# A change to a kernel

A Trainium2 kernel in raw Bass. Each change is traced through the code before it is run; then its result is given, and at the end why.

## The inputs

From the reference program:

~~~python
kernel_name = 'mk_conv_seq_d2_conv_nchw32_r4_f5168c'
~~~

The reference program's inputs, by name, type and shape:

~~~text
x: float32 [16, 32, 32, 32]
L0_conv_w1: float32 [32, 32, 3, 3]
L0_conv_b1: float32 [32]
L0_conv_w2: float32 [32, 64, 3, 3]
L0_conv_b2: float32 [32]
L0_conv_w3: float32 [32, 96, 3, 3]
L0_conv_b3: float32 [32]
L0_conv_w4: float32 [32, 128, 3, 3]
L0_conv_b4: float32 [32]
L0_conv_w5: float32 [32, 160, 3, 3]
L0_conv_b5: float32 [32]
L0_conv_w6: float32 [32, 160, 3, 3]
L0_conv_b6: float32 [32]
L0_conv_H: float32 [32, 32]
L1_conv_w1: float32 [192, 32, 1, 1]
L1_conv_w2: float32 [192, 1, 3, 3]
L1_conv_w3: float32 [32, 192, 1, 1]
~~~

## The kernel

This version passes the check below. Parts that the changes do not touch are left out, as marked.

~~~python
import numpy as np
import concourse.bass as bass
from concourse import mybir
from contextlib import ExitStack
F32 = mybir.dt.float32
F32R = mybir.dt.float32r
F16 = mybir.dt.float16
BF16 = mybir.dt.bfloat16
ALU = mybir.AluOpType
ACT = mybir.ActivationFunctionType
AX = mybir.AxisListType
B, C, S = 16, 32, 32
PX = S * S
NP = 128
PAIRS = B // 2
BATCH = 4
NB = B // BATCH
PLANES = 192
NG = PLANES // C
NT = NG * NB
QMAX = 7.0
SMALL = 1e-8
MAGIC = 12582912.0
IN_BF16 = MAGIC + 0x4340
ZERO = 192.0
HALF = 512
GRANT = 4
MADE = 12
# ... lines 29 to 37 left out
CUT = 386
SLOT = 3 * CUT
assert SLOT >= BATCH * FIELD
W1 = NG * NP
W3 = 2 * W1
WX = W3 + NG * 16
W2 = WX + NG * 9
# ... lines 45 to 47 left out
def fields_phase(keep, batch, m, q):
    pi, pl = q // 2, q % 2
    two = keep.fields[32 * q:32 * q + 32, batch, FIELD * m:FIELD * (m + 2)]
# ... lines 51 to 53 left out
def dense_block(nc, block, semaphore, x_res, x_pads, x_mix, w_conv, bias, w_mix, h_cols, h_rows, b6, w_int, ident_in, keep):
    with ExitStack() as ctx:
        def sb(name, shape, dt=F32):
            return ctx.enter_context(nc.sbuf_tensor(name, shape, dt))
# ... lines 58 to 69 left out
        w2_sum = sb("w2_sum", [NP, NG])
# ... lines 71 to 83 left out
        sums_ps = ctx.enter_context(nc.psum_tensor("sums_ps", [NP, 4, HALF], F32))
# ... lines 85 to 106 left out
        s3_done, st_done, sum_done = sem("s3_done"), sem("st_done"), sem("sum_done")
# ... lines 108 to 112 left out
        def steps(eng, step):
# ... lines 114 to 116 left out
            with eng.Fori(0, 2) as k:
# ... lines 118 to 123 left out
        def conv_sums(s, u):
            return (mix_ps if is_first(s) else sums_ps)[:, 2 * u:2 * u + 2]
        def own_sum(s, u, f):
            return conv_sums(s, u)[64:NP, (f - 1) // 2, :]
        def side_sums(s, u, f):
            if f == 4:
                return conv_sums(s, u)[:, 0, :]
            return sums_ps[:, 2 * u + 1, :] if is_first(s) else mix_ps[:, u, :]
        def banks(p, u):
            return sums_ps if not u and is_before_last(p) else mix_ps
# ... lines 134 to 143 left out
        def mixed(p, u):
            at = 0 if is_before_last(p) else PX // 4 * u
            return banks(p, u)[0:96, :, at:at + PX // 4] if is_before_last(p) else mix_ps[0:96, :, at:at + PX // 4]
# ... lines 147 to 149 left out
        def _(sp):
# ... lines 151 to 178 left out
            sp.dma_start(bias_sb[:], bias).then_inc(c_in, 16)
# ... lines 180 to 186 left out
            def step(s, odd, batch):
# ... lines 188 to 214 left out
                sp.wait_ge(mx_done, p + GRANT)
# ... lines 216 to 218 left out
        def _(pool):
            nc.gpsimd.memset(keep.magic[:], IN_BF16).then_inc(keep.made, 1)
            nc.gpsimd.memset(keep.fields[:], 0.0).then_inc(fields_zeroed, 1)
            nc.gpsimd.memset(keep.minus_zero[:], -ZERO).then_inc(keep.made, 1)
            nc.gpsimd.memset(keep.zero_pt[:], ZERO).then_inc(keep.made, 1)
            nc.gpsimd.memset(keep.c2_most[:], 0.0).then_inc(keep.made, 1)
            pool.wait_ge(w_quantised, 1)
            w_q = keep.w_q
            for g in range(NG):
                pool.wait_ge(own_ready[1], (2 + g // 3) * 3 + 1)
                values = w_q[:, W3:WX].rearrange("p (g t) -> p g t", t=16)[:, g, :]
                nc.gpsimd.tensor_tensor(
                    out=keep.diag[:, g], in0=keep.blocks[:].unsqueeze(1).broadcast_to([NP, 16, C]),
                    in1=values.unsqueeze(2).broadcast_to([NP, 16, C]), op=ALU.mult).then_inc(keep.made, 1)
            w3 = w_q[:, W1:W3].rearrange("p (g m) -> p g m", m=NP)
            pool.wait_ge(own_ready[1], 4 * 3 + 1)
            for half in (0, 64):
                nc.gpsimd.tensor_copy(keep.w3_swap[:, :, half:half + 64], w3[:, :, 64 - half:NP - half])\
                    .then_inc(keep.made, 1)
        @block.scalar
        def _(act):
            def relu(s, f, u):
# ... lines 241 to 249 left out
                nc.scalar.activation(r[u][:], by_rows(conv_sums(s, u)[0:64, (f - 1) // 2, :]),
                                     ACT.Relu, bias=bias_sb[0:64, f - 1:f]).then_inc(relu_done[u], 1)
            def take_part(s, f, u):
# ... lines 253 to 261 left out
                nc.scalar.activation(part[u][:], by_rows(own_sum(s, u, f)),
                                     ACT.Identity, bias=bias_sb[64:NP, f - 1:f]).then_inc(part_out[u], 1)
            def high_2(s, u):
                act.wait_ge(added[u], s * 2 + 1)
                nc.scalar.activation(own(2, u, 0), part[u][:], ACT.Relu).then_inc(high2_done[u], 1)
# ... lines 267 to 271 left out
            def high_f(s, u):
# ... lines 273 to 277 left out
                nc.scalar.activation(F_hl[u][:, 0], F[u][:], ACT.Relu).then_inc(f_hi[u], 1)
            def high_4(s, u):
# ... lines 280 to 282 left out
                for h in range(2):
                    k = slice(32 * h, 32 * h + 32)
                    last = nc.scalar.activation(X4[u][k, h], part[u][k].rearrange("p a b l -> p (a b l)"), ACT.Relu)
                last.then_inc(x4_hi[u], 1)
            def copy_4(u):
                for h in range(2):
                    k = slice(32 * h, 32 * h + 32)
                    last = nc.scalar.activation(X4[u][64:96, h], part[u][k].rearrange("p a b l -> p (a b l)"),
                                                ACT.Relu)
                last.then_inc(x4_copied[u], 1)
            def take_mix(p, u, groups=range(8)):
                n = p * 2 + u
                act.wait_ge(s1_done, p + GRANT)
# ... lines 296 to 361 left out
            act.wait_ge(sum_done, 2 * PAIRS - 2)
            for q in range(4):
                nc.scalar.activation(fields_phase(keep, NB - 1, 0, q), values_phase(keep, NB - 1, 0, q), ACT.Copy)
            act.wait_ge(sum_done, 2 * PAIRS)
            for q in range(4):
                last = nc.scalar.activation(fields_phase(keep, NB - 1, 2, q), values_phase(keep, NB - 1, 2, q),
                                            ACT.Copy)
            last.then_inc(keep.last_fields, 1)
        @block.vector
        def _(dve):
            for free in (zt_done, st_done, mx_done):
                dve.sem_inc(free, GRANT)
# ... lines 374 to 381 left out
            def split_2(s, u):
                dve.wait_ge(high2_done[u], s + 1)
                for b in range(2):
                    last = nc.vector.scalar_tensor_tensor(
                        out=own(2, u, 1)[:, :, b, :], in0=part[u][:, :, b, :], scalar=0.0,
                        in1=own(2, u, 0)[:, :, b, :].bitcast(F32), op0=ALU.max, op1=ALU.subtract)
                last.then_inc(own_ready[u], 1)
# ... lines 389 to 410 left out
            def low_4(s, u):
                dve.wait_ge(x4_hi[u], s + 1)
                for h in range(2):
                    k, low = slice(32 * h, 32 * h + 32), slice(32 - 32 * h, 64 - 32 * h)
                    last = nc.vector.scalar_tensor_tensor(
                        out=X4[u][low, h], in0=part[u][k].rearrange("p a b l -> p (a b l)"), scalar=0.0,
                        in1=X4[u][k, h].bitcast(F32), op0=ALU.max, op1=ALU.subtract)
                last.then_inc(x4_lo[u], 1)
            def turn_s1(p, u):
                n = p * 2 + u
                dve.wait_ge(s1_done, p + (1 + GRANT + (u if is_before_last(p) else 0)))
                dve.wait_ge(s3_done, n + (GRANT - 1))
# ... lines 423 to 425 left out
            def turn_back(p, u):
                dve.wait_ge(s3_done, p * 2 + u + (1 + GRANT))
                nc.vector.transpose(
                    St[:, u].rearrange("p (l i) -> p l i", i=C),
                    banks(p, u)[:, 2 + u, 0:PX // 4].rearrange("p (o l) -> p l o", o=C)).then_inc(st_done, 1)
            def add_up(p, u, odd, batch):
                m, pair = 2 * (1 - odd) + u, 1 - odd
                if u == 0:
                    dve.wait_ge(c_in, 32)
                    dve.wait_ge(xb_in[pair], (batch + 1) * 16)
                dve.wait_ge(st_done, p * 2 + u + (1 + GRANT))
                st = St[:, u].rearrange("p (l pi i) -> p pi l i", l=PH // 2, pi=2)
                xt = xb[pair][:, u].rearrange("p (l pi i) -> p pi l i", l=PH // 2, pi=2)
                for pi in range(2):
                    for a in range(2):
                        k = slice(64 * a, 64 * a + 64)
                        last = nc.vector.scalar_tensor_tensor(
                            out=keep.values[64 * pi:64 * pi + 64, batch, m, PH // 2 * a:PH // 2 * (a + 1), :],
                            in0=st[k, pi], scalar=b6_sb[k], in1=xt[k, pi], op0=ALU.add, op1=ALU.add)
                last.then_inc(sum_done, 1)
            def largest(p, odd, batch):
                dve.wait_ge(sum_done, p * 2 + 2)
                m = 2 * (1 - odd)
                nc.vector.tensor_reduce(keep.mx[:, bass.ts(p, 1)], keep.values[:, batch, m:m + 2],
                                        AX.XYZ, ALU.max, apply_absolute_value=True).then_inc(mx_done, 1)
            def largest_last(u):
                dve.wait_ge(sum_done, 2 * PAIRS - 1 + u)
                nc.vector.tensor_reduce(keep.mx[:, PAIRS - 1 + u:PAIRS + u], keep.values[:, NB - 1, 2 + u],
                                        AX.XY, ALU.max, apply_absolute_value=True).then_inc(mx_done, 1)
# ... lines 455 to 459 left out
            def link(ins):
                done[0] += 1
                ins.then_inc(chain, 1)
                dve.wait_ge(chain, done[0])
            def weight_peaks():
                w = w_raw[:].rearrange("p n m -> p (n m)")
                dve.wait_ge(int_in, 16)
                nc.vector.tensor_reduce(stat[:, 0:1], w[:, 0:W1], AX.X, ALU.max, apply_absolute_value=True)
                nc.vector.tensor_reduce(stat[:, 1:2], w[:, WX:W2], AX.X, ALU.max, apply_absolute_value=True)
                nc.vector.tensor_reduce(stat[:, 2:3], w[:, W1:W3], AX.X, ALU.max, apply_absolute_value=True)\
                    .then_inc(stat_ready, 1)
            def top_weights():
                dve.wait_ge(stat_turned, 1)
                dve.wait_ge(id_in, 16)
                link(nc.vector.tensor_reduce(top[:], sums_ps[0:3, 1, 0:NP], AX.X, ALU.max))
                nc.vector.tensor_scalar(top_d[:], ident[0:3, 0:3], top[:], None, ALU.mult).then_inc(top_ready, 1)
            def weight_scales():
                dve.wait_ge(spread, 1)
                link(nc.vector.tensor_scalar(keep.w_scale[:], sums_ps[:, 3, HALF - 3:HALF], 1.0 / QMAX, SMALL,
# ... lines 479 to 481 left out
            def quantise_weights():
                w = w_raw[:].rearrange("p n m -> p (n m)")
                for n, (a, b) in enumerate(((0, W1), (W3, W2), (W1, W3))):
                    last = nc.vector.tensor_scalar(w[:, a:b], w[:, a:b], inv[:, n:n + 1], MAGIC,
                                                   ALU.mult, ALU.add)
                link(last)
                link(nc.vector.tensor_scalar(keep.w_q[:], w[:, 0:W2], MAGIC, None, ALU.subtract))
            def sum_weights():
                w_q = keep.w_q
                link(nc.vector.tensor_reduce(w2_sum[:], w_q[:, WX:W2].rearrange("p (g t) -> p g t", t=9),
                                             AX.X, ALU.add))
                nc.vector.tensor_scalar(keep.w2_bias[:], w2_sum[:], -ZERO, None, ALU.mult)
                with nc.allow_low_precision("sums of at most 42, exact in bfloat16"):
                    nc.vector.tensor_reduce(keep.w3_sum[:], w_q[:, W1:W3].rearrange("p (g m) -> p m g", m=NP),
                                            AX.X, ALU.add)
                for q in range(4):
                    last = nc.vector.tensor_copy(keep.blocks[32 * q:32 * q + 32],
                                                 ident[32 * q:32 * q + 32, 32 * q:32 * q + 32])
                last.then_inc(w_quantised, 1)
# ... lines 501 to 508 left out
            def low_w(n):
                dve.wait_ge(w_hi, n + 1)
                cols = slice(64 if n in ALONE else 0, NP)
# ... lines 512 to 530 left out
            def step(s, odd, batch):
                p = s - 1
                before = 1 - odd, batch - odd
                if is_last(s):
# ... lines 535 to 537 left out
                    add_up(p - 1, 0, *before)
                    turn_s1(p, 0)
                    add_up(p - 1, 1, *before)
                    turn_back(p, 0)
                    add_up(p, 0, odd, batch)
                    largest(p - 1, *before)
# ... lines 544 to 575 left out
                if has_finish(s):
                    add_up(p - 1, 0, *before)
# ... lines 578 to 588 left out
                if has_finish(s):
                    add_up(p - 1, 1, *before)
                    largest(p - 1, *before)
                    into_fields(*before)
# ... lines 593 to 610 left out
        def _(pe):
            pe.sem_inc(s3_done, GRANT)
            pe.sem_inc(s1_done, GRANT)
            def conv(s, u, f, n, bank, start):
                for d in range(3):
                    for h, (wp, xp) in enumerate(((0, 0), (0, 1), (1, 0))):
                        last = nc.tensor.matmul(conv_sums(s, u)[:, bank, :], w_hl[:, wp, n, d, :],
                                                D[f][u][:, xp, :, 4 * d:4 * d + RUN],
                                                start=start and d == 0 and h == 0,
                                                stop=d == 2 and h == 2, skip_group_check=True)
                return last
# ... lines 622 to 624 left out
            def turn_peaks():
# ... lines 626 to 628 left out
                nc.tensor.transpose(sums_ps[0:3, 1, 0:NP], stat[:], ident[:]).then_inc(stat_turned, 1)
            def spread_weights():
                pe.wait_ge(top_ready, 1)
                pe.wait_ge(added[1], 1)
                nc.tensor.matmul(sums_ps[:, 3, HALF - 3:HALF], ones[0:3, :], top_d[:], start=True, stop=True)\
# ... lines 634 to 643 left out
            def conv0_first(u):
                for n, (w, x) in enumerate(((0, 0), (1, 0), (0, 1))):
# ... lines 646 to 652 left out
                    for d in range(3):
                        last = nc.tensor.matmul(conv_sums(0, u)[:, 0, :], w_hl[:, w, 0, d, :],
                                                D[0][u][:, x, :, 4 * d:4 * d + RUN], start=n == 0 and d == 0,
                                                stop=n == 2 and d == 2, skip_group_check=True)
                last.then_inc(conv0_done[u], 1)
# ... lines 658 to 660 left out
            def conv_alone(s, u, f, n):
                weights(s, n + 1)
                for d in range(3):
                    for w, x in ((0, 1), (1, 0)):
                        last = nc.tensor.matmul(side_sums(s, u, f), w_hl[:, w, n, d, :],
                                                D[f - 1][u][:, x, :, 4 * d:4 * d + RUN],
                                                start=d == 0 and w == 0, stop=d == 2 and w == 1, skip_group_check=True)
                last.then_inc(conv_done[u], 1)
# ... lines 669 to 683 left out
            def mix_ready(p, u):
                pe.wait_ge(f_lo[u], p + 1)
                if banks(p, u) is not sums_ps:
                    for done in (zt_done, st_done) if u else (zt_done,):
                        pe.wait_ge(done, p * 2 + GRANT)
# ... lines 689 to 691 left out
            def mix_rows(p, u, g):
                h, k = g // 4, slice(NP * (g % 4), NP * (g % 4) + NP)
                if g >= 4:
                    pe.wait_ge(y_out, (p * 2 + u) * 8 + (g - 3))
                elif banks(p, u) is sums_ps and g % 2 == 0:
                    pe.wait_ge(added[g // 2], 2 * PAIRS)
                y = banks(p, u)[:, g % 4, 0:MIX]
                for n, (wp, xp) in enumerate(((0, 0), (0, 1), (1, 0))):
                    nc.tensor.matmul(y, F_hl[u][:, xp, h, k], mix_hl[:, wp],
                                     start=n == 0, stop=False, skip_group_check=True)
            def mix_x4(p, u, g):
                nc.tensor.matmul(banks(p, u)[:, g % 4, 0:MIX], X4[u][:, g // 4, NP * (g % 4):NP * (g % 4) + NP],
                                 mix4_hl[:], start=False, stop=True, skip_group_check=True).then_inc(y_done, 1)
            def mix(p, u, rows_first=0):
                mix_ready(p, u)
                for g in range(rows_first):
                    mix_rows(p, u, g)
                mix_x4_ready(p, u)
                for g in range(rows_first):
                    mix_x4(p, u, g)
                for g in range(rows_first, 8):
                    mix_rows(p, u, g)
                    mix_x4(p, u, g)
            def stage1(p, *us):
                pe.wait_ge(y_out, p * 16 + 8 * (us[-1] + 1))
                pe.sem_inc(s1_begun, 1)
                out = banks(p, us[0])
                for d in range(3):
                    for j in range(4):
                        k = slice(32 * j, 32 * j + 32)
                        for dy in range(3):
                            at = 96 * d + 32 * dy
                            y = Y[k, us[0]:us[-1] + 1, :, at:at + 32].rearrange("k u g o -> k (u g) o")
                            last = nc.tensor.matmul(out[32 * dy:32 * dy + 32, j, 0:PX // 4 * len(us)], hc[k, d], y,
                                                    start=d == 0, stop=d == 2, skip_group_check=True)
                last.then_inc(s1_done, 1)
            def stage3(p, u):
                pe.wait_ge(zt_done, p * 2 + (u + 1 + GRANT))
                zt = Zt[:, u, :].rearrange("p (o q l) -> p q o l", q=4, o=C)
                for q in range(4):
# ... lines 732 to 737 stand in the diff
                if is_last(s):
                    mix_ready(p, 0)
                    for g in range(4):
                        mix_rows(p, 0, g)
                    mix_x4_ready(p, 0)
                    for g in range(4):
                        mix_x4(p, 0, g)
                    for g in range(4, 8):
                        mix_rows(p, 0, g)
                        mix_x4(p, 0, g)
                    pe.wait_ge(zt_done, p * 2 + GRANT)
                    for u in range(2):
                        stage3(p - 1, u)
                    stage1(p, 0)
                    mix_ready(p, 1)
                    mix_x4_ready(p, 1)
                    for g in range(4):
                        mix_rows(p, 1, g)
                        mix_x4(p, 1, g)
                    stage3(p, 0)
                    for g in range(4, 8):
# ... lines 759 to 765 stand in the diff
                    conv0_first(1)
                    conv0_on(0, 0)
                    conv1_alone(0, 0)
                    conv0_on(0, 1)
                    conv1_alone(0, 1)
                else:
                    if is_second(s):
                        conv0_on(1, 0)
                        pe.wait_ge(scales_ready, 1)
                        conv0_on(1, 1)
                        transform_ready()
                        for u in range(2):
                            pe.wait_ge(added[u], 2)
                    else:
                        conv0(s, 0)
                        conv0_on(s, 0)
                        conv0(s, 1)
                        conv0_on(s, 1)
                    mix(p, 0, 4 if is_second(s) else 0)
                    conv1_alone(s, 0)
                    conv1_alone(s, 1)
                conv1(s, 0)
                conv1(s, 1)
                if has_finish(s):
                    pe.wait_ge(y_out, p * 16 + 8)
                    stage3(p - 1, 0)
                    stage3(p - 1, 1)
# ... lines 793 to 796 left out
                    conv0(1, 0)
                    conv0(1, 1)
                    spread_weights()
                if dct:
                    mix(p, 1)
                conv3(s, 0)
                conv3(s, 1)
                if dct:
                    stage1(p, 0, 1)
            pe.wait_ge(ones_set, 1)
            for _ in range(8):
                nc.tensor.matmul(mix_ps[:, 3, 0:NP], ones[:], ones[:], start=True, stop=True)
            steps(pe, step)
def quantised_block(nc, block, semaphore, out, keep):
    w_q, fields, ident, ones = keep.w_q, keep.fields, keep.ident, keep.ones
    minus_zero, zero_pt, c2_most, w3_swap, diag = (
        keep.minus_zero, keep.zero_pt, keep.c2_most, keep.w3_swap, keep.diag)
    with ExitStack() as ctx:
        def sb(name, shape, dt=F32):
            return ctx.enter_context(nc.sbuf_tensor("q_" + name, shape, dt))
        def sem(name):
            return semaphore("q_" + name)
        stat = sb("stat", [NP, 3])
        top = sb("top", [1, 3])
        sc = sb("sc", [NP, 3, 5])
        last_scale = sb("last_scale", [NP, 1])
        w1_bias = sb("w1_bias", [NP, NG])
# ... lines 824 to 833 stand in the diff
        ps = ctx.enter_context(nc.psum_tensor("ps", [NP, 8, HALF], F32))
        turned_ps, spread_ps = ps[:, 6], ps[:, 7]
        chain = sem("chain")
        stat_ready, turned, top_ready, spread = sem("stat_ready"), sem("turned"), sem("top_ready"), sem("spread")
        scale_ready = sem("scale_ready")
        xq_ready, xq_act = sem("xq_ready"), sem("xq_act")
        w1_summed, w1_bias_ready = sem("w1_summed"), sem("w1_bias_ready")
        c1_folded, c2_folded, c2_peaks = sem("c1_folded"), sem("c2_folded"), sem("c2_peaks")
        c2_half = sem("c2_half")
        c1_done, c1_out, c1_out_dve = sem("c1_done"), sem("c1_out"), sem("c1_out_dve")
        q2_ready = sem("q2_ready")
        c2_done, c2_out = sem("c2_done"), sem("c2_out")
        q3_ready, q3_act = sem("q3_ready"), sem("q3_act")
        scale_read = sem("scale_read")
        c3_done, c3_out = sem("c3_done"), sem("c3_out")
        stored = [[sem(f"stored{n}{h}") for h in range(2)] for n in range(2)]
        @block.sync
        def _(sp):
            for b in range(NB):
                for h in range(2):
                    sp.wait_ge(c3_out, 2 * b + h + 1)
                    at = slice(HALF * h, HALF * h + HALF)
                    sp.dma_start(out[b, :, at], res[:, b % 2, at]).then_inc(stored[b % 2][h], 16)
            for n in range(2):
                for h in range(2):
# ... lines 859 to 865 stand in the diff
            act.wait_ge(scale_ready, 1)
# ... lines 867 to 880 stand in the diff
                    act.wait_ge(c2_done, g * NB + (b + 1))
                    nc.scalar.activation(I[:, g, b, 0:PX], ps[:, 2 * b:2 * b + 2].rearrange("p k n -> p (k n)"),
                                         ACT.Relu, bias=keep.w2_bias[:, bass.ts(g, 1)]).then_inc(c2_out, 1)
            act.wait_ge(scale_ready, 3)
            for b in range(NB):
                mine = slice(5 if b == 0 else 4, NG)
                nc.scalar.activation(Iq[:, mine, b, 0:PX], I[:, mine, b, 0:PX], ACT.Identity, bias=zero_pt[:],
# ... lines 888 to 895 stand in the diff
                done[0] += 1
                ins.then_inc(chain, 1)
                dve.wait_ge(chain, done[0])
            def rescale(n, between=None):
                v = sc[:, n]
                if n:
                    link(nc.vector.tensor_tensor(out=v[:, 0:1], in0=sc[:, n - 1, 2:3],
                                                 in1=keep.w_scale[:, n - 1:n], op=ALU.mult))
                dve.wait_ge(turned, n + 1)
                nc.vector.tensor_reduce(top[0:1, n:n + 1], turned_ps[0:1, 0:NP], AX.X, ALU.max)\
                    .then_inc(top_ready, 1)
                if between:
                    between()
                dve.wait_ge(spread, n + 1)
                if n:
                    link(nc.vector.tensor_tensor(out=v[:, 1:2], in0=spread_ps[:, 0:1], in1=v[:, 0:1],
                                                 op=ALU.mult))
                    link(nc.vector.tensor_scalar(v[:, 2:3], v[:, 1:2], 1.0 / QMAX, SMALL, ALU.mult, ALU.max))
                    link(nc.vector.reciprocal(v[:, 4:5], v[:, 2:3]))
                    nc.vector.tensor_tensor(out=v[:, 3:4], in0=v[:, 0:1], in1=v[:, 4:5],
                                            op=ALU.mult).then_inc(scale_ready, 1)
                else:
                    link(nc.vector.tensor_scalar(v[:, 2:3], spread_ps[:, 0:1], 1.0 / QMAX, SMALL,
                                                 ALU.mult, ALU.max))
                    nc.vector.reciprocal(v[:, 3:4], v[:, 2:3]).then_inc(scale_ready, 1)
                dve.wait_ge(scale_ready, n + 1)
            def keep_w1_bias():
                dve.wait_ge(w1_summed, 1)
                nc.vector.tensor_copy(w1_bias[:], ps[:, 5, 0:NG]).then_inc(w1_bias_ready, 1)
# ... lines 925 to 956 stand in the diff
                for b in range(NB):
                    nc.vector.tensor_scalar(q2[:, par, b], I[:, g, b, :], sc[:, 1, 3:4], ZERO,
                                            ALU.mult, ALU.add).then_inc(q2_ready, 1)
            def peaks(g):
                for b in range(NB):
                    dve.wait_ge(c2_out, g * NB + (b + 1 + GRANT))
                    dve.wait_ge(c2_folded, g * NB + (b - 1 + GRANT))
                    most = c2_most[:, b % 2]
                    nc.vector.tensor_tensor(out=most, in0=most, in1=I[:, g, b, 0:PX],
                                            op=ALU.max).then_inc(c2_folded, 1)
            def fold_peaks():
                dve.wait_ge(c2_folded, (NG - 1) * NB + GRANT)
                link(nc.vector.tensor_tensor(out=c2_most[:, 0], in0=c2_most[:, 0], in1=c2_most[:, 1], op=ALU.max))
                half = PX // 2
                link(nc.vector.tensor_tensor(out=c2_most[:, 1, 0:half], in0=c2_most[:, 0, 0:half],
                                             in1=c2_most[:, 0, half:PX], op=ALU.max))
                nc.vector.tensor_reduce(c2_peak[:, NB:NB + 1], c2_most[:, 1, 0:half], AX.X, ALU.max)
            def last_peaks(g):
                for b in range(NB):
                    dve.wait_ge(c2_out, g * NB + (b + 1 + GRANT))
                    nc.vector.tensor_scalar(I[:, g, b, 0:PX], I[:, g, b, 0:PX], 0.0, 0.0, ALU.max, ALU.max,
                                            accum_out=c2_peak[:, b:b + 1]).then_inc(c2_peaks, 1)
            quantise(0, 0)
            quantise(1, 1)
            with dve.Fori(0, NG // 2 - 1) as k:
                for par in range(2):
                    peaks(k * 2 + par)
                    quantise(k * 2 + (par + 2), par)
            peaks(NG - 2)
            fold_peaks()
            last_peaks(NG - 1)
            dve.wait_ge(c2_peaks, NB)
            nc.vector.tensor_reduce(stat[:, 2:3], c2_peak[:], AX.X, ALU.max).then_inc(stat_ready, 1)
            rescale(2)
            nc.vector.tensor_tensor(out=last_scale[:], in0=sc[:, 2, 2:3], in1=keep.w_scale[:, 2:3],
                                    op=ALU.mult).then_inc(scale_read, 1)
            dve.wait_ge(scale_read, 1)
            def add_result(b):
                for h in range(2):
# ... lines 996 to 998 left out
                    at = slice(HALF * h, HALF * h + HALF)
                    nc.vector.scalar_tensor_tensor(
                        out=res[:, b % 2, at], in0=ps[:, 2 * b + h], scalar=last_scale[:],
                        in1=keep.values[:, b].rearrange("p m l i -> p (m l i)")[:, at],
                        op0=ALU.mult, op1=ALU.add).then_inc(c3_out, 1)
            for b in range(NB):
                mine = slice(0, 5 if b == 0 else 4)
                nc.vector.tensor_scalar(Iq[:, mine, b, 0:PX], I[:, mine, b, 0:PX], sc[:, 2, 3:4], ZERO,
                                        ALU.mult, ALU.add).then_inc(q3_ready, 1)
                if b:
                    add_result(b - 1)
            add_result(NB - 1)
        @block.tensor
        def _(pe):
            def spread_stat(n, between=None):
                pe.wait_ge(stat_ready, n + 1)
                nc.tensor.transpose(turned_ps[0:1, 0:NP], stat[:, n:n + 1], ident[:]).then_inc(turned, 1)
                if between:
                    between()
                pe.wait_ge(top_ready, n + 1)
                nc.tensor.matmul(spread_ps[:, 0:1], ones[0:1, :], top[0:1, n:n + 1],
                                 start=True, stop=True).then_inc(spread, 1)
            def keep_busy(count, bank=5):
                for _ in range(count):
                    nc.tensor.matmul(ps[:, bank], w_q[:, 0:NP], w_q[:, 0:HALF], start=True, stop=True)
            def sum_w1():
                for g in range(NG):
                    last = nc.tensor.matmul(ps[:, 5, g:g + 1], w_q[:, NP * g:NP * g + NP], minus_zero[:, 0:1],
                                            start=True, stop=True)
                last.then_inc(w1_summed, 1)
# ... lines 1029 to 1057 stand in the diff
            spread_stat(1, between=lambda: keep_busy(2))
            for links in range(LINKS + 5, LINKS + 8):
                pe.wait_ge(chain, links)
# ... lines 1061 to 1067 stand in the diff
                if g:
                    pe.wait_ge(c2_out, (g - 1) * NB + two + 2 + GRANT)
                for n, quarter in enumerate(zip(*(c2_tile(row, col) for row in range(2) for col in range(2)))):
                    if n in C2_TURNS:
                        pe.wait_ge(c2_half, sets * 8 + C2_TURNS[n])
                    for row, col, b, h, pi, u, v, first, final in quarter:
                        rows = slice(64 * row, 64 * row + 64)
                        field = q2[rows, par, two + b, 2 * h * FIELD:2 * (h + 1) * FIELD]\
                            .rearrange("p (m l i) -> p m l i", m=2, i=FS)
                        at = 4 * (2 * u + v) + 2 * pi
                        last = nc.tensor.matmul(
                            ps[64 * col:64 * col + 64, 2 * (two + b) + h],
                            diag[rows, g, at:at + 2].rearrange("p q c -> p (q c)"),
                            field[:, :, u:u + PH, v:v + PH], start=first and row == b,
                            stop=final and row != b, skip_group_check=True)
                        if final and row == b:
                            last.then_inc(c2_half, 1)
                last.then_inc(c2_done, 2)
            for g in range(NG):
                for two in range(0, NB, 2):
                    c2_pair(g, two)
            def zero_points(*banks):
                for bank in banks:
                    nc.tensor.matmul(ps[:, bank], keep.w3_sum[:], minus_zero[:], start=True, stop=False,
                                     skip_group_check=True)
            for b in range(NB - 1):
                pe.wait_ge(c2_out, NT - NB + b + 1 + GRANT)
                keep_busy(2, 2 * b)
                pe.wait_ge(c2_peaks, b + 1)
                keep_busy(2, 2 * b)
                if b < 2:
                    zero_points(2 * b, 2 * b + 1)
            pe.wait_ge(c2_out, NT + GRANT)
            spread_stat(2, between=lambda: zero_points(4, 5))
            for links in range(LINKS + 9, LINKS + 12):
                pe.wait_ge(chain, links)
                keep_busy(1, 6)
            pe.wait_ge(scale_read, 1)
            keep_busy(4, 6)
            zero_points(6, 7)
            for b in range(NB):
                pe.wait_ge(q3_ready, b + 1)
                pe.wait_ge(q3_act, b + 1)
                for h in range(2):
                    bank = ps[:, 2 * b + h]
                    for g in range(NG):
                        w3 = w3_swap[:, g] if b % 2 else w_q[:, W1 + NP * g:W1 + NP * g + NP]
                        last = nc.tensor.matmul(bank, w3,
                                                Iq[:, g, b, HALF * h:HALF * h + HALF], start=False,
                                                stop=g == NG - 1, skip_group_check=True)
                    last.then_inc(c3_done, 1)
def c2_tile(row, col):
    for b, h in ((0, 0), (0, 1), (1, 0), (1, 1)) if row == 0 else ((1, 0), (1, 1), (0, 0), (0, 1)):
        pi = col ^ b
        taps = [(u, v) for u in range(2) for v in ((row,) if row == pi else (0, 1))]
# ... lines 1123 to 1140 stand in the diff
    keep = Kept()
    with ExitStack() as ctx:
        def sb(name, shape, dt=F32):
            return ctx.enter_context(nc.sbuf_tensor(name, shape, dt))
        keep.fields = sb("fields", [NP, NB, SLOT])
        keep.values = sb("values", [NP, NB, BATCH, PH, PH])
        keep.mx = sb("mx", [NP, PAIRS + 1])
        keep.ident, keep.ones = sb("ident", [NP, NP]), sb("ones", [NP, NP])
        keep.magic = sb("magic", [NP, 1])
        keep.blocks = sb("blocks", [NP, C], BF16)
        keep.minus_zero, keep.zero_pt = sb("minus_zero", [NP, HALF], BF16), sb("zero_pt", [NP, 1])
        keep.c2_most = sb("c2_most", [NP, 2, PX], F16)
        keep.w3_swap = sb("w3_swap", [NP, NG, NP], BF16)
        keep.diag = sb("diag", [NP, NG, 16, C], BF16)
        keep.w2_bias = sb("w2_bias", [NP, NG])
        keep.w3_sum = sb("w3_sum", [NP, NP], BF16)
        keep.w_scale = sb("w_scale", [NP, 3])
        keep.w_q = sb("w_q", [NP, W2], BF16)
        def semaphore(name):
            return ctx.enter_context(nc.semaphore(name))
        keep.made, keep.last_fields, keep.mx_done = semaphore("made"), semaphore("last_fields"), semaphore("mx_done")
        block = ctx.enter_context(nc.Block())
        dense_block(nc, block, semaphore, x_res, x_pads, x_mix, w_conv, bias, w_mix, h_cols, h_rows, b6, w_int, ident, keep)
        quantised_block(nc, block, semaphore, out, keep)
def lay_out(a):
    f = {n: np.asarray(v) for n, v in a.items()}
    groups = ((0, (1, 2)), (0, (3, 4)), (1, (0, 2)), (1, (3, 4)), (2, (3, 4)), (3, (0, 4)))
    w_conv = np.zeros((4, C, len(groups), 3, 2, 2, C), np.float32)
    for n, (feature, convs) in enumerate(groups):
        for h, conv in enumerate(convs):
            if conv:
                w = f[f"L0_conv_w{conv}"][:, C * feature:C * feature + C]
                for q, u in enumerate((0, 1, -1, 2)):
# ... lines 1174 to 1177 left out
    for q, u in enumerate((0, 2, -2, 4)):
# ... lines 1179 to 1182 left out
    bias = np.stack([np.tile(f[f"L0_conv_b{n}"], 4) for n in range(1, 5)], 1)
# ... lines 1184 to 1199 left out
    w1 = np.zeros((BATCH, C, NG, BATCH, C), np.float32)
    w3 = np.zeros((BATCH, C, NG, BATCH, C), np.float32)
    for m in range(BATCH):
        w1[m, :, :, m, :] = f["L1_conv_w1"].reshape(NG, C, C).transpose(2, 0, 1)
        w3[m, :, :, m, :] = f["L1_conv_w3"].reshape(C, NG, C).transpose(2, 1, 0)
    w2 = np.tile(f["L1_conv_w2"].reshape(NG, C, 9).transpose(1, 0, 2).reshape(C, NG * 9), (4, 1))
    w_x = np.zeros((2, 2, C, NG, 2, 2, 2, 2), np.float32)
    taps = f["L1_conv_w2"].reshape(NG, C, 3, 3)
# ... lines 1208 to 1214 left out
    return {
        "x_res": x_res.reshape(PAIRS, NP, 2 * PX // 4), "x_pads": x_pads.reshape(B, NP, DSZ), "w_conv": w_conv.reshape(NP, 6, 3 * NP), "bias": bias,
# ... lines 1217 to 1233 left out
~~~

## The check

Each version is built for the chip and then run in the instruction-level simulator with its race detector on. The run must end, and the outputs must be finite and agree with the reference within bounds. A version can fail by a data race, a semaphore race, a deadlock, NaN or inf, wrong values, a read of memory that it has not written, or a refusal by the build. The simulator fills memory that was never written with NaN and refuses most reads of bytes that still belong to an earlier tile.

## Change 1, to the kernel above

~~~diff
--- before.py
+++ after.py
@@ -732,6 +732,10 @@
                     last = nc.tensor.matmul(banks(p, u)[32 * q:32 * q + 32, 2 + u, 0:PX // 4], hr[:], zt[:, q],
                                             start=True, stop=True, skip_group_check=True)
                 last.then_inc(s3_done, 1)
+            def idle(count):
+                for _ in range(count):
+                    nc.tensor.matmul(sums_ps[:, 0], keep.w_q[:, 0:NP], keep.minus_zero[:], start=True, stop=True,
+                                     skip_group_check=True)
             def step(s, odd, batch):
                 p = s - 1
                 dct = not is_first(s)
@@ -759,7 +763,15 @@
                         mix_rows(p, 1, g)
                         mix_x4(p, 1, g)
                     stage1(p, 1)
+                    pe.wait_ge(keep.made, MADE)
+                    pe.wait_ge(st_done, p * 2 + (1 + GRANT))
+                    idle(5)
                     stage3(p, 1)
+                    idle(2)
+                    pe.wait_ge(st_done, p * 2 + (2 + GRANT))
+                    idle(5)
+                    pe.wait_ge(sum_done, p * 2 + 2)
+                    idle(1)
                     return
                 if is_first(s):
                     conv0_first(0)
@@ -824,10 +836,12 @@
         xq = sb("xq", [NP, NB, SLOT])
         x_low = xq[:].bitcast(BF16).rearrange("p b (n k) -> p (b n) k", k=2)[:, :, 0]
         I = sb("I", [NP, NG, NB, SLOT], F16)
-        by_two = I[:].rearrange("p g b (k n) -> p g (b k) n", n=CUT)
+        by_tile = I[:].rearrange("p g b (k n) -> p (g b k n)", n=CUT).rearrange("p (t n) -> p t n", n=2 * CUT)
+        x_cuts = xq[:].rearrange("p b (k n) -> p (b k) n", n=CUT)
+        f_cuts = fields[:].rearrange("p b (k n) -> p (b k) n", n=CUT)
         Iq = I[:].bitcast(BF16)
-        c1_peak = sb("c1_peak", [NP, NG // 2 * len(C1_DVE) + 1])
-        c1_most = sb("c1_most", [NP, 2, 2, CUT], F16)
+        c1_peak = sb("c1_peak", [NP, len(C1_DVE) + 1])
+        c1_most = sb("c1_most", [NP, 2, 2 * CUT], F16)
         c2_peak = sb("c2_peak", [NP, NB + 1])
         q2 = sb("q2", [NP, 2, NB, SLOT], BF16)
         res = sb("res", [NP, 2, BATCH * PH * PH])
@@ -859,7 +873,6 @@
                     sp.wait_ge(stored[n][h], 16 * NB // 2)
         @block.scalar
         def _(act):
-            act.sem_inc(c1_out, GRANT)
             act.sem_inc(c2_out, GRANT)
             act.wait_ge(keep.made, MADE)
             act.wait_ge(keep.last_fields, 1)
@@ -867,14 +880,13 @@
             nc.scalar.activation(xq[:, NB - 1, :], fields[:, NB - 1], ACT.Identity,
                                  bias=keep.magic[:], scale=sc[:, 0, 3:4]).then_inc(xq_act, 1)
             act.wait_ge(w1_bias_ready, 1)
-            with act.Fori(0, NG // 2) as k:
-                for j in C1_ACT:
-                    act.wait_ge(c1_done, k * C1_TILES + (j + 1))
-                    if j in C1_OFFSET:
-                        nc.scalar.activation(c1_tile(by_two, k, j), c1_slot(ps, j), ACT.Relu).then_inc(c1_out, 1)
-                    else:
-                        nc.scalar.activation(c1_tile(by_two, k, j), c1_slot(ps, j), ACT.Relu,
-                                             bias=w1_bias[:, bass.ts(k * 2 + c1_group(j), 1)]).then_inc(c1_out, 1)
+            for n in C1_ACT:
+                act.wait_ge(c1_done, n + 1)
+                if n in C1_OFFSET:
+                    nc.scalar.activation(c1_tile(by_tile, n), c1_slot(ps, n), ACT.Relu).then_inc(c1_out, 1)
+                else:
+                    nc.scalar.activation(c1_tile(by_tile, n), c1_slot(ps, n), ACT.Relu,
+                                         bias=w1_bias[:, n // 6:n // 6 + 1]).then_inc(c1_out, 1)
             act.wait_ge(scale_ready, 2)
             with act.Fori(0, NG) as g:
                 for b in range(NB):
@@ -888,8 +900,6 @@
                                      scale=sc[:, 2, 3:4]).then_inc(q3_act, 1)
         @block.vector
         def _(dve):
-            dve.sem_inc(c1_out_dve, GRANT)
-            dve.sem_inc(c1_folded, GRANT)
             dve.sem_inc(c2_folded, GRANT)
             done = [0]
             def link(ins):
@@ -925,32 +935,36 @@
             dve.wait_ge(keep.made, MADE)
             dve.wait_ge(keep.mx_done, GRANT + PAIRS + 1)
             nc.vector.tensor_reduce(stat[:, 0:1], keep.mx[:], AX.X, ALU.max).then_inc(stat_ready, 1)
-            link(nc.vector.memset(c1_most[:], 0.0))
             rescale(0, between=keep_w1_bias)
-            for b in range(NB - 1):
-                nc.vector.tensor_scalar(xq[:, b, :], fields[:, b], sc[:, 0, 3:4], IN_BF16,
+            for cuts in (slice(0, 2), slice(2, 6), slice(6, 9)):
+                nc.vector.tensor_scalar(x_cuts[:, cuts], f_cuts[:, cuts], sc[:, 0, 3:4], IN_BF16,
                                         ALU.mult, ALU.add).then_inc(xq_ready, 1)
-            with dve.Fori(0, NG // 2) as k:
-                since = 0
-                for n, j in enumerate(C1_DVE):
-                    dve.wait_ge(c1_done, k * C1_TILES + (j + 1))
-                    nc.vector.tensor_scalar(c1_tile(by_two, k, j), c1_slot(ps, j), 0.0, 0.0, ALU.max, ALU.max,
-                                            accum_out=c1_peak[:, bass.ts(k * len(C1_DVE) + n, 1)])\
-                        .then_inc(c1_out_dve, 1)
-                    until = C1_ACT.index(j + 1) if n < len(C1_DVE) - 1 else len(C1_ACT)
-                    for i in range(since, until):
-                        dve.wait_ge(c1_out, k * len(C1_ACT) + (i + 1 + GRANT))
-                        dve.wait_ge(c1_folded, k * len(C1_ACT) + (max(i - 1, 0) + GRANT))
-                        most = c1_most[:, i % 2]
-                        nc.vector.tensor_tensor(out=most, in0=most, in1=c1_tile(by_two, k, C1_ACT[i]),
-                                                op=ALU.max).then_inc(c1_folded, 1)
-                    since = until
-            dve.wait_ge(c1_out_dve, NG // 2 * len(C1_DVE) + GRANT)
-            dve.wait_ge(c1_folded, NG // 2 * len(C1_ACT) + GRANT)
+            def fold_pair(i):
+                dve.wait_ge(c1_out, 2 * i + 2)
+                if i == 1:
+                    nc.vector.tensor_tensor(out=c1_most[:], in0=c1_pair(by_tile, 0), in1=c1_pair(by_tile, 1),
+                                            op=ALU.max).then_inc(c1_folded, 1)
+                else:
+                    dve.wait_ge(c1_folded, i - 1)
+                    nc.vector.tensor_tensor(out=c1_most[:], in0=c1_most[:], in1=c1_pair(by_tile, i),
+                                            op=ALU.max).then_inc(c1_folded, 1)
+            since = 1
+            for m, n in enumerate(C1_DVE):
+                until = sum(pair[1] < n for pair in C1_PAIRS)
+                for i in range(since, until):
+                    fold_pair(i)
+                since = max(since, until)
+                dve.wait_ge(c1_done, n + 1)
+                nc.vector.tensor_scalar(c1_tile(by_tile, n), c1_slot(ps, n), 0.0, 0.0, ALU.max, ALU.max,
+                                        accum_out=c1_peak[:, m:m + 1]).then_inc(c1_out_dve, 1)
+            for i in range(since, len(C1_PAIRS)):
+                fold_pair(i)
+            dve.wait_ge(c1_out_dve, len(C1_DVE))
+            dve.wait_ge(c1_folded, len(C1_PAIRS) - 1)
             link(nc.vector.tensor_tensor(out=c1_most[:, 0], in0=c1_most[:, 0], in1=c1_most[:, 1], op=ALU.max))
-            link(nc.vector.tensor_tensor(out=c1_most[:, 1, 0], in0=c1_most[:, 0, 0], in1=c1_most[:, 0, 1],
-                                         op=ALU.max))
-            link(nc.vector.tensor_reduce(c1_peak[:, NG // 2 * len(C1_DVE):], c1_most[:, 1, 0], AX.X, ALU.max))
+            link(nc.vector.tensor_tensor(out=c1_most[:, 1, 0:CUT], in0=c1_most[:, 0, 0:CUT],
+                                         in1=c1_most[:, 0, CUT:2 * CUT], op=ALU.max))
+            link(nc.vector.tensor_reduce(c1_peak[:, len(C1_DVE):], c1_most[:, 1, 0:CUT], AX.X, ALU.max))
             nc.vector.tensor_reduce(stat[:, 1:2], c1_peak[:], AX.X, ALU.max).then_inc(stat_ready, 1)
             rescale(1)
             def quantise(g, par):
@@ -1029,29 +1043,32 @@
             pe.wait_ge(keep.made, MADE)
             spread_stat(0, between=sum_w1)
             pe.wait_ge(w1_bias_ready, 1)
-            with pe.Fori(0, NG // 2) as k:
-                for j in range(C1_TILES):
-                    last_in = (j - 4) % C1_TILES
-                    mine, out_by = (C1_DVE, c1_out_dve) if last_in in C1_DVE else (C1_ACT, c1_out)
-                    before = mine.index(last_in) - (0 if j >= 4 else len(mine))
-                    pe.wait_ge(out_by, k * len(mine) + (before + 1 + GRANT))
-                    par, first = divmod(2 * j, NB * 3)
-                    pe.wait_ge(xq_ready, min((first + 1) // 3 + 1, NB - 1) if par == 0 else NB - 1)
-                    if par or (first + 1) // 3 == NB - 1:
-                        pe.wait_ge(xq_act, 1)
-                    for h in range(2):
-                        if j in C1_OFFSET:
-                            nc.tensor.matmul(c1_slot(ps, j)[:, h], w_q[:, bass.ts(k * 2 + par, NP)],
-                                             minus_zero[:, 0:CUT], start=True, stop=False)
-                        at = CUT * (first + h)
-                        last = nc.tensor.matmul(c1_slot(ps, j)[:, h], w_q[:, bass.ts(k * 2 + par, NP)],
-                                                x_low[:, at:at + CUT],
-                                                start=j not in C1_OFFSET, stop=True)
-                    last.then_inc(c1_done, 1)
-            pe.wait_ge(c1_out_dve, NG // 2 * len(C1_DVE) + GRANT)
-            for left in range(3, -1, -1):
-                pe.wait_ge(c1_folded, NG // 2 * len(C1_ACT) - left + GRANT)
-                keep_busy(2)
+            def offset(n):
+                for h in range(2):
+                    nc.tensor.matmul(c1_slot(ps, n)[:, h], w_q[:, NP * (n // 6):NP * (n // 6) + NP],
+                                     minus_zero[:, 0:CUT], start=True, stop=False, skip_group_check=True)
+            for n in C1_AHEAD:
+                offset(n)
+            for n in range(C1_TILES):
+                if n >= 4:
+                    mine, out_by = (C1_DVE, c1_out_dve) if n - 4 in C1_DVE else (C1_ACT, c1_out)
+                    pe.wait_ge(out_by, mine.index(n - 4) + 1)
+                if n < 6:
+                    pe.wait_ge(xq_ready, (1, 2, 2, 3, 3, 3)[n])
+                if n == 4:
+                    pe.wait_ge(xq_act, 1)
+                if n in C1_OFFSET and n not in C1_AHEAD:
+                    offset(n)
+                for h in range(2):
+                    at = CUT * (2 * (n % 6) + h)
+                    last = nc.tensor.matmul(c1_slot(ps, n)[:, h], w_q[:, NP * (n // 6):NP * (n // 6) + NP],
+                                            x_low[:, at:at + CUT], start=n not in C1_OFFSET, stop=True,
+                                            skip_group_check=True)
+                last.then_inc(c1_done, 1)
+            for left in range(1, -1, -1):
+                pe.wait_ge(c1_folded, len(C1_PAIRS) - 1 - left)
+                keep_busy(4 - left)
+            pe.wait_ge(c1_out_dve, len(C1_DVE))
             for links in range(LINKS + 1, LINKS + 4):
                 pe.wait_ge(chain, links)
                 keep_busy(1)
@@ -1061,7 +1078,6 @@
                 keep_busy(1)
             pe.wait_ge(scale_ready, 2)
             keep_busy(2)
-            pe.wait_ge(c1_out_dve, NG // 2 * len(C1_DVE) + GRANT)
             def c2_pair(g, two):
                 par, sets = g % 2, (g * NB + two) // 2
                 pe.wait_ge(q2_ready, g * NB + two + 2)
@@ -1123,18 +1139,20 @@
         for n, (u, v) in enumerate(taps):
             yield row, col, b, h, pi, u, v, n == 0, n == len(taps) - 1
 C2_TURNS = {4: 2, 8: 6, 10: 8}
-LINKS = 2
-C1_OFFSET = [0, 2, 3, 6, 7, 10, 11]
-C1_TILES = 12
-C1_DVE = [2, 6, 10]
-C1_ACT = [j for j in range(C1_TILES) if j not in C1_DVE]
-def c1_slot(ps, j):
-    return ps[:, 2 * (j % 4):2 * (j % 4) + 2, 0:CUT]
-def c1_group(j):
-    return divmod(2 * j, NB * 3)[0]
-def c1_tile(by_two, k, j):
-    par, first = divmod(2 * j, NB * 3)
-    return by_two[:, k * 2 + par, first:first + 2, :]
+LINKS = 1
+C1_TILES = 6 * NG
+C1_DVE = [4, 8, 13, 17, 22, 26, 31, 35]
+C1_ACT = [n for n in range(C1_TILES) if n not in C1_DVE]
+C1_PAIRS = list(zip(C1_ACT[0::2], C1_ACT[1::2]))
+C1_OFFSET = C1_DVE + [0, 1, 2, 6, 7, 11, 12, 16, 20, 24, 25, 29, 33]
+C1_AHEAD = [0, 1, 2]
+def c1_slot(ps, n):
+    return ps[:, 2 * (n % 4):2 * (n % 4) + 2, 0:CUT]
+def c1_tile(by_tile, n):
+    return by_tile[:, n].rearrange("p (k i) -> p k i", k=2)
+def c1_pair(by_tile, i):
+    a, b = C1_PAIRS[i]
+    return by_tile[:, a:b + 1:b - a]
 class Kept:
     pass
 def program(nc, x_res, x_pads, x_mix, w_conv, bias, w_mix, h_cols, h_rows, b6, w_int, ident, out):
~~~

### Trace

Step 1, the hunks in order.
- Dense `step`, last pair: `idle` matmuls into `sums_ps[:, 0]`, with new waits on `keep.made`, `st_done` and `sum_done`.
- Views: `by_two` becomes `by_tile`, and `x_cuts` and `f_cuts` are new. `c1_peak` is [128, 9] and `c1_most` is [128, 2, 772] F16.
- The three `GRANT` increments of `c1_out`, `c1_out_dve` and `c1_folded` are removed.
- Scalar: the C1 loop is unrolled over `C1_ACT`.
- Vector: the memset link is gone, `xq` is written in three cut ranges, and `fold_pair` is added.
- Tensor: `offset`, `C1_AHEAD`, an unrolled loop over 36 tiles, and a reordered tail of `keep_busy`. A later `c1_out_dve` wait is deleted.
- Constants: `LINKS = 1`, new `C1_*` lists and helpers.

Step 2, `idle`. It reads `keep.w_q[:, 0:NP]` and `keep.minus_zero[:]`; who writes them first? The GpSimd counts of `made` are magic 1, minus_zero 1, zero_pt 1, c2_most 1, diag 6 and w3_swap 2, which total 12 = `MADE`. GpSimd waits for `w_quantised` before the later ones, so both operands are ready at `pe.wait_ge(keep.made, MADE)`. The operands are bf16 [128,128] and [128,512], and the output is one bank of 512 fp32: legal.

Is bank 0 of `sums_ps` still being read? `banks(p, 0)` is `sums_ps` for the last pair. `stage3(p, 0)` writes bank 2, and `turn_back(p, 0)` reads it and raises `st_done` to p*2+1+GRANT. That is the value awaited before the first `idle`. `turn_s1(p, 0)` comes earlier in the same vector queue and feeds `stage3(p, 0)` through `zt_done`. Part of its body is left out, but the wait orders its result. `stage3(p, 1)` uses `mix_ps` bank 3, so bank 0 is idle.

Deadlock: `sum_done >= 2p+2` needs `turn_back(p, 1)`, which needs `stage3(p, 1)`, issued before that wait. This hunk closes.

Step 3, views. `I` holds 6*4*1158 = 27792 elements per partition; divided by 772 this is exactly 36. Six tiles make 4632 = one group, so tile n belongs to group n//6 and cuts 2(n%6), 2(n%6)+1, matching `at = CUT * (2 * (n % 6) + h)`. `c1_tile` is [128,2,386], like `c1_slot`. `c1_most` keeps its byte count (2*772 against 2*2*386 F16), so space is no concern.

Step 4, `xq`. Vector writes cuts 0-1, 2-5 and 6-8, and Scalar writes slot 3, which is cuts 9-11. Tiles 0 to 5 need cuts (0,1) count 1; (2,3) 2; (4,5) 2; (6,7) 3; (8,9) 3 plus `xq_act`; (10,11) `xq_act`. The tuple (1,2,2,3,3,3) and `if n == 4` cover them, and later tiles follow on the same queue.

Step 5, lists. `C1_ACT` has 28 entries: 0,1,2,3,5,6,7,9,10,11,12,14,15,16,18,19,20,21,23,24,25,27,28,29,30,32,33,34. The pairs are (0,1),(2,3),(5,6),(7,9),(10,11),(12,14),(15,16),(18,19),(20,21),(23,24),(25,27),(28,29),(30,32),(33,34): 14 of them. The slice `a:b + 1:b - a` always gives two tiles (7:10:2 gives 7 and 9). All eight DVE tiles are in `C1_OFFSET`, so their missing bias is supplied by the matmul. Offset ACT tiles take no bias.

Step 6, the ahead offsets. Tiles 0, 1 and 2 write banks 0-1, 2-3 and 4-5 with `start=True`. Bank 5 held the w1 sums, read by `keep_w1_bias`; `pe.wait_ge(w1_bias_ready, 1)` comes first. Tile 3 takes banks 6-7, which held the turned and spread values; it waits for `xq_ready` 3, after Vector has read both in `rescale(0)`. Each bank holds one group at a time, so no `first_mm` clears another group's bits.

Step 7, fold order. Vector trips:
- n=4: until=2, fold 1 needs c1_out 4 (tiles 0-3, none waiting on Vector), then tile 4.
- n=17: folds 5 and 6 need c1_out 14 (tile 16). PE tiles up to 16 need DVE tiles up to 12, already emitted.
- n=31: until=12; n=35: until=14, so folds 12 and 13 precede tile 35.
No cycle arises. Fold 1 writes all of `c1_most` from pairs 0 and 1 without needing the removed memset, and fold i waits for `c1_folded >= i - 1`. The total is 13 = `len(C1_PAIRS) - 1`. With the memset link gone, `rescale(0)` makes one link, so `LINKS = 1`, and the next three are still +1 to +3.

Step 8, slot reuse in the loop. Tile n waits for tile n-4: n=4 waits c1_out 1; n=8 waits c1_out_dve 1; n=35 waits c1_out_dve 7 (tile 31). Without the grants the counts start at zero and agree. Slots 0 to 3 are kept apart inside the loop.

Step 9, the tail. The code is `for left in range(1, -1, -1): pe.wait_ge(c1_folded, len(C1_PAIRS) - 1 - left)` then `keep_busy(4 - left)`, with default `bank=5`. What does bank 5 hold then? `c1_slot` for tile 34: 34 % 4 = 2, banks 4 and 5. Tile 34 is in `C1_ACT`, so Scalar reads it through `nc.scalar.activation(c1_tile(by_tile, n), c1_slot(ps, n), ...)`, and its increment brings `c1_out` to 28.

First trip: left=1, the wait is `c1_folded >= 12`. Fold 12 is pair (30,32), and its own wait is `c1_out >= 26`, which means tile 32 was evacuated. Tiles 33 and 34 are counts 27 and 28. So `keep_busy(3)` may issue while Scalar has not yet read, or is reading, tile 34.

Does another wait cover it? Tile 34 on PE waited for tile 30, tile 35 for c1_out_dve 7. Fold 13 needs c1_out 28, but only the second trip waits for it. `pe.wait_ge(c1_out_dve, len(C1_DVE))` now follows the loop and in any case counts Vector tiles. Nothing orders Scalar's read of bank 5 before the three matmuls with `start=True`.

Step 10, the old tail for contrast. There the last tile in banks 4-5 was j=10, a DVE tile, and the `c1_out_dve` wait came before the first `keep_busy`. The new lists gave that slot to Scalar.

Timing also favours overlap. Fold 12 can begin once tile 32 is out, while Scalar still has tiles 33 and 34 of 772 columns each. The Trainium skill's PSUM page says a TensorE write and a ScalarE read of one bank and quadrant at once is a collision that the hardware does not arbitrate.

Step 11, the rest. The deleted `c1_out_dve` wait before `c2_pair` is covered by the one after the loop. `c2_pair` follows `scale_ready` 2, which is past every fold.

Step 12, weighing. Indices, counts, offsets and `idle` all hold. The one fault is the first `keep_busy(3)` into bank 5, unordered against Scalar's read of tile 34. Overwritten values would be a consequence of it, but the unordered access to the bank comes first. The forecast is a data race on PSUM.

Verdict before the run: it fails with a data race (chance of passing: 4 in 100).

### Result

The version failed with a data race.

~~~text
PsumBankConflict: PSUM bank conflict (core 0): PE WRITE(ps) and the earlier Activation READ(ps) both use PSUM bank 5, partitions 0-31, and nothing orders them: the earlier instruction is Activation instruction #357 and engine PE is only synchronized with Activation instructions through #355.
Prior Instruction I-3787 : ACT Activation wait:S[q_c1_done]>=35 out=[dt.float16@q_I_set+26248:[[27792, 128], [1, 772]]] in=[dt.float32@ps_set+2048:[[4096, 128], [512, 2], [1, 386]], dt.float32@q_w1_bias_set+5:[[6, 128], [1, 1]], 1, 0] func=ActivationFunctionType.Relu  update:S[q_c1_out]++1
Current Instruction I-4353 :  PE Matmult wait:S[q_c1_folded]>=12 out=[dt.float32@ps_set+2560:[[4096, 128], [1, 512]]] in=[dt.bfloat16@w_q_set:[[1686, 128], [1, 512]], dt.bfloat16@w_q_set:[[1686, 128], [1, 128]]] start_tensor_calc=True stop_tensor_calc=True tile_size=(128, 128) tile_position=(0, 0) 
~~~

## Trying a fix

Step 9 already found it. ACT #357 is tile 34's evacuation: it waits for `q_c1_done` 35 and reads banks 4 and 5 from `ps_set+2048`. PE wrote `ps_set+2560`, bank 5, after `q_c1_folded` 12, which vouches for ACT only through tile 32, two activations earlier, #355.

~~~diff
--- before.py
+++ after.py
@@ -1068,5 +1068,5 @@
             for left in range(1, -1, -1):
                 pe.wait_ge(c1_folded, len(C1_PAIRS) - 1 - left)
-                keep_busy(4 - left)
+                keep_busy(4 - left, 0)
             pe.wait_ge(c1_out_dve, len(C1_DVE))
             for links in range(LINKS + 1, LINKS + 4):
~~~

Fold 12 waited for `c1_out` 26, which is tile 32, the last user of banks 0 and 1. Both trips may therefore write bank 0 while Scalar reads tiles 33 and 34. Later bank 5 fillers follow `c1_folded` 13, hence `c1_out` 28. No count changes, and c2 restarts bank 0 from the same PE queue. The remaining risk is a second fault behind the first, perhaps in left-out lines. Chance of passing: 88 in 100.

The patched version passed the check.

The passing run confirms that bank 0 is free by fold 12 and that the race on bank 5 was the only fault the check saw; the patched version was not run on a chip. The patch cures the fault and gives up no filler.

The forecast's "Both trips" overlapping Scalar's reads is false: the second waits for fold 13, hence `c1_out` 28. Waiting for `c1_out` 28 before the loop would also cure it, with more order.

## Why change 1 failed

The Trainium skill's PSUM page gives the deciding rule: two engines on one bank and quadrant must be kept apart. That page says an overlap is a hardware error with wrong read data, so a chip is exposed whenever the two overlap; not run.

Before the change, the wait for all of `c1_out_dve` ahead of the tail was enough, because a Vector tile was the last in banks 4 and 5. The change both gave that slot to Scalar and moved the wait behind the loop.

The trace in hindsight. Step 9 decided it, and step 10 correctly named the lost protection. Step 7's words "none waiting on Vector" hold for slot reuse only: tiles 0 to 3 do wait for `xq_ready`, which Vector raises earlier in its own queue, so no cycle follows. Step 9's remark that the moved wait "in any case counts Vector tiles" is misleading. The eighth count of `c1_out_dve` is tile 35, which stands behind fold 13 and its wait for `c1_out` 28 in Vector's queue. Left ahead of the loop, that wait would still have ordered Scalar's read of tile 34 before the fillers.

Step 2 rests partly on left-out lines (`is_before_last`, the rest of `turn_s1`, and where `turn_back(p, 1)` is called). The failing run reached the C1 tail without an earlier report, and the patched version, which differs in one line, passed. That settles the simulator's view of `idle`, the views, the counts and the fold order, taken together.

To carry over. When tiles are redistributed between evacuating engines, or a wait is moved past filler matmuls, recompute for each filler matmul which tile last held its bank and which engine reads it, and check that the waits before it imply that very read's increment, directly or through another engine's queue.
